# A change to a kernel

A Trainium2 kernel in raw Bass. Each change is traced through the code before it is run; then its result is given, and at the end why.

## The inputs

From the reference program:

~~~python
kernel_name = 'mk_flamingo_gated_d1_seqx_r4_2bcc33'
~~~

The reference program's inputs, by name, type and shape:

~~~text
x: float32 [8, 256, 512]
ctx_2048: float32 [8, 256, 512]
mask_Bx1x2048_fk1: float32 [8, 1, 512]
g_xattn: float32 [1]
g_ffn: float32 [1]
L0_xattn_Wq: float32 [256, 256]
L0_xattn_bq: float32 [256]
L0_xattn_Wk: float32 [256, 256]
L0_xattn_bk: float32 [256]
L0_xattn_Wv: float32 [256, 256]
L0_xattn_bv: float32 [256]
L0_ffn_Wr: float32 [32, 512]
L0_ffn_U: float32 [32, 512, 16]
L0_ffn_V: float32 [32, 16, 512]
L0_ffn_attr: float32 [32, 32]
L0_ffn_Wa: float32 [1, 32]
~~~

## The kernel

This version passes the check below. Parts that the changes do not touch are left out, as marked.

~~~python
import concourse.bass as bass
from concourse import mybir
from contextlib import ExitStack
F32 = mybir.dt.float32
F32R = mybir.dt.float32r
ALU = mybir.AluOpType
ACT = mybir.ActivationFunctionType
AX_X = mybir.AxisListType.X
B, C, T = 8, 256, 512
D = 16
HG = 4
NG = 4
NT = T // 128
NC = C // 128
# ... lines 15 to 36 left out
def build(nc, x, ctx_, mask, mask_cols, mask_quads, g_x, g_f, wqT, wkT, wvT, bq, bk, bv, wu, v2, attr, wa, out):
    with ExitStack() as st_:
# ... lines 39 to 50 left out
        wq_lo, wq_hi = sb("wq_lo", [128, NC, C], F32R), sb("wq_hi", [128, NC, C], F32R)
# ... lines 52 to 75 left out
        xn_hi, xn_lo = sb("xn_hi", [128, NC, T], F32R), sb("xn_lo", [128, NC, T], F32R)
# ... lines 77 to 146 left out
        def parts_of(b, ct, hi, lo, place):
            if isinstance(b, int) and b == 0 and ct == 1:
                return first_second_half[place:place + 2]
# ... lines 150 to 158 left out
        max_banks = st_.enter_context(nc.psum_tensor("max_banks", [128, 3, 512], F32))
        max_bank = [max_banks[:, i] for i in range(3)]
        exp_banks = st_.enter_context(nc.psum_tensor("exp_banks", [128, 2, 512], F32))
        pv_bank = bank("pv_bank")
        pair_banks = st_.enter_context(nc.psum_tensor("pair_banks", [128, 2, 512], F32))
        bankA, bankB = pair_banks[:, 0], pair_banks[:, 1]
# ... lines 165 to 192 left out
        q_proj, k_proj, v_proj = sem("q_proj"), sem("k_proj"), sem("v_proj")
# ... lines 194 to 201 left out
        xn_done, xn_hi_done, ctx_hi_done, h_done = (
            sem(n) for n in ("xn_done", "xn_hi_done", "ctx_hi_done", "h_done"))
        q_biased, k_biased, q_hi_done, k_hi_done = (
            sem(n) for n in ("q_biased", "k_biased", "q_hi_done", "k_hi_done"))
# ... lines 206 to 228 left out
        def wait_apart(eng, place, *waits):
            for s, value in waits:
                wait(eng, s, value)
            eng.memset(carrier[0:1, place:place + 1], 0.0)
# ... lines 233 to 239 left out
        def max_bank_of(g, u):
            return max_bank[MAX_BANKS[g * UNITS + u]]
# ... lines 242 to 473 left out
        def _(pool):
# ... lines 475 to 502 left out
            def low_xn(b, ct):
                pool.wait_ge(xn_hi_done, b * 2 + (ct + 1))
                low_part(pool, xn_lo[:, ct], x_sb[:, ct], xn_hi[:, ct], xn_split)
# ... lines 506 to 594 left out
            def mask_q(b, ct):
                pool.wait_ge(q_biased, b * 2 + (ct + 1))
# ... lines 597 to 739 left out
        def _(act):
# ... lines 741 to 750 left out
            def high_xn(b, ct):
                act.wait_ge(xn_done, b * 2 + (ct + 1))
                wait(act, q_proj, b * 2)
                act.activation(xn_hi[:, ct], x_sb[:, ct], ACT.Copy).then_inc(xn_hi_done, 1)
# ... lines 755 to 762 left out
            def bias_q(b, ct, bank=bankB):
# ... lines 764 to 768 left out
                act.activation(qf[:], bank[:], ACT.Identity, bias=bq_sb[:, ct:ct + 1], scale=0.25)\
                   .then_inc(q_biased, 1)
            def bias_k(b, ct, bank=bankB):
# ... lines 772 to 792 left out
            def copy_second_v(b):
                act.wait_ge(v_proj, b)
                wait(act, v_ready, b * NG)
                act.activation(v_biased[:, 2:4], bankB.rearrange("p (s c) -> p s c", s=2), ACT.Copy)\
# ... lines 797 to 819 left out
            high_weights(q_consts, 32, wq_sb, wq_hi[:], wq_hi_done)
            bias_k(0, 0, bankA)
# ... lines 822 to 831 left out
            bias_k(0, 1, bankA)
# ... lines 833 to 841 left out
            act.activation(first_max_T[:], bankA[0:2 * UNITS, 0:128], ACT.Copy).then_inc(first_max_copied, 1)
# ... lines 843 to 848 left out
            def body(b, first, last, inputs_left):
                hW, hX, hY = b * 2 - 2, b * 2 - 1, b * 2
                for n in range(SLOTS):
                    g, s = divmod(n, NT)
                    if n == 2 and first:
                        bias_q(b + 1, 0, bankA)
# ... lines 855 to 860 left out
                    if n == 7 and not last:
                        bias_q(b + 1, 1, bankA)
                        bias_k(b + 1, 1, bankB)
# ... lines 864 to 875 left out
                    if n == 14 and inputs_left:
                        bias_q(b + 2, 0, bankA)
                        bias_k(b + 2, 0, bankB)
# ... lines 879 to 881 left out
                    if n == 2 and first:
                        bias_k(b + 1, 0, bankB)
# ... lines 884 to 925 left out
            act.activation(zT[:], bankA[:], ACT.Copy).then_inc(zT_copied, 1)
            exp_scores(B * 2 - 1)
        @block.vector
        def _(dve):
# ... lines 930 to 998 left out
            def split_hT(h):
                dve.wait_ge(hT_hi_done, h + 1)
                dve.tensor_tensor(hT_lo[:], bankA[:], hT_hi[:].bitcast(F32), ALU.subtract).then_inc(hT_split, 1)
# ... lines 1002 to 1050 left out
            low_part(dve, xn_lo[:, 0], x_sb[:, 0], xn_hi[:, 0], xn_split)
# ... lines 1052 to 1054 left out
            low_part(dve, xn_lo[:, 1], x_sb[:, 1], xn_hi[:, 1], xn_split)
            dve.wait_ge(wq_hi_done, 1)
            low_part(dve, wq_lo[:], wq_sb, wq_hi[:], wq_split)
# ... lines 1058 to 1062 left out
            dve.wait_ge(q_biased, 1)
# ... lines 1064 to 1174 left out
            def last_hT(h):
                dve.wait_ge(h_T, h + 1)
                dve.wait_ge(ffn_in, h)
                dve.tensor_copy(hT_hi[:], bankA[:]).then_inc(hT_hi_done, 1)
                split_hT(h)
            def last_scores(h):
                dve.wait_ge(ffn_in, h + 1)
                dve.wait_ge(z_done, h)
                dve.tensor_copy(hU[:, PAD:PAD + E_], max_bank[0][:, 0:E_]).then_inc(hU_done, 1)
# ... lines 1184 to 1190 left out
            def last_z(h):
# ... lines 1192 to 1194 left out
                for bank, start, s0, s1 in ((max_bank[0], E_, 0, E_FIRST), (max_bank[1], 0, E_FIRST, E_)):
                    count = s1 - s0
                    dve.tensor_tensor(z[:, s0 * R:s1 * R].rearrange("p (s r) -> p s r", r=R),
                                      bank[:, start:start + count * R].rearrange("p (s r) -> p s r", r=R),
                                      gs[:, s0:s1].unsqueeze(2).to_broadcast([128, count, R]), ALU.mult)\
                       .then_inc(z_done, 1)
            def last_zT(h):
                dve.wait_ge(z_T, h + 1)
                dve.wait_ge(ffn_out, h)
                dve.tensor_copy(zT_hi[:], bankA[:]).then_inc(zT_hi_done, 1)
                dve.wait_ge(zT_hi_done, h + 1)
                dve.tensor_tensor(zT_lo[:], bankA[:], zT_hi[:].bitcast(F32), ALU.subtract).then_inc(zT_split, 1)
            def last_add(h):
                dve.wait_ge(ffn_out, h + 1)
                dve.wait_ge(y_stored, h * 16)
                dve.tensor_tensor(y[:], bankB[:], xp_last[:], ALU.add).then_inc(y_done, 1)
# ... lines 1211 to 1237 left out
        def _(pe):
            released = {"A": (z_done, 0), "B": (z_done, 0)}
            banks = {"A": bankA, "B": bankB}
# ... lines 1241 to 1269 left out
            def tiles(parts, count, cols=slice(None)):
                return [[t[:, c, cols] for c in range(count)] for t in parts]
            def column_tiles(parts):
                return [[t[:, k * 128:(k + 1) * 128] for k in range(NT)] for t in parts]
            def project_q(b, ct, name="B"):
                pe.wait_ge(xn_split, b * 2 + 2)
                take(name, q_biased, b * 2 + (ct + 1))
                product(banks[name][:], tiles((wq_hi, wq_lo), NC, slice(ct * 128, (ct + 1) * 128)),
                        tiles((xn_hi, xn_lo), NC), q_proj)
            def project_k(b, ct, name="B"):
                pe.wait_ge(ctx_split, b * 2 + 2)
                take(name, k_biased, b * 2 + (ct + 1))
                product((bankA if name == "A" else bankB)[:], tiles((wk_hi, wk_lo), NC, slice(ct * 128, (ct + 1) * 128)),
# ... lines 1283 to 1289 left out
            def project_qk(b, ct, phase):
                if phase == 0:
                    pe.wait_ge(xn_split, b * 2 + 2)
                    pe.wait_ge(ctx_split, b * 2 + 2)
                    take_pair((q_biased, b * 2 + ct + 1), (k_biased, b * 2 + ct + 1))
                cols = slice(ct * 128, (ct + 1) * 128)
                sides = (((wq_hi, wq_lo), (xn_hi, xn_lo)), ((wk_hi, wk_lo), (ctx_hi, ctx_lo)))
                terms = [(lambda i, rows, c=c, a=a: sides[i][0][a][rows, c, cols], lambda i, rows, c=c, r=r: sides[i][1][r][rows, c])
                         for c in range(NC) for a, r in ((0, 0), (0, 1), (1, 0))]
                row_tiles(phase, (bankA, bankB), terms, qk_half, b * 2 + ct - 1, (q_proj, k_proj))
# ... lines 1300 to 1325 left out
                    wait(pe, max_done, (b * NG + g) * UNITS + (v + 1 - max_bank_age(g, v)))
                    rows = slice(e * 64, e * 64 + K_MAX)
                    pe.matmul(max_bank_of(g, v)[:], qa[rows, g, p, tt * 128:(tt + 1) * 128], ka[rows, g, p],
                              start=True, stop=True).then_inc(max_logits, 1)
            def exp_pair(b, g, s, p, last):
                if s == 0 and p == 0:
                    pe.wait_ge(max_loaded[g], b * 32 + (32 if g else 64))
                n = g * NT + s
                pair = ((b * NG + g) * NT + s) * PAIRS + p
                if isinstance(b, int) and b == 0 and n == 0 and p == 0:
                    pe.wait_ge(v_biased_done, 2)
                if two_pairs(n - 1, last):
                    pe.wait_ge(exp_done, pair - 1)
                elif p and two_pairs(n, last):
                    pe.wait_ge(max_done, B * NG * UNITS)
                else:
                    wait(pe, exp_done, pair)
                banks = logit_banks(n, p, last)
                for e in range(2):
                    rows = slice(e * 64, e * 64 + K_EXP)
                    pe.matmul(banks[:, e], ka[rows, g, p, s * 128:(s + 1) * 128], qa[rows, g, p],
                              start=True, stop=True).then_inc(exp_logits, 1)
            def probs_v(b, g, s):
                G = b * NG + g
                pe.wait_ge(exp_done, (G * NT + s + 1) * PAIRS)
                if s == 0:
                    pe.wait_ge(v_ready, G + 1)
                    wait(pe, pv_T, G)
                for j in range(HG):
                    mm = pe.matmul(pv_bank[32 * j:32 * j + 32], v_ext[:, g, s, j], probs[:, s % 2, j],
                                   start=(s == 0), stop=(s == NT - 1), skip_group_check=True)
                mm.then_inc(pv_step, 1)
            def transpose4(dst, tiles, done):
                for k in range(NT):
                    mm = pe.transpose(dst[:, k * 128:(k + 1) * 128], tiles(k), ident[:])
                mm.then_inc(done, 1)
            def turn_rows(src, start, done):
                pe.matmul(pair_banks[:, 0, start:start + 64], wq_hi[0:64, 0, 0:128], wq_hi[0:64, 0, 0:64], start=True, stop=True)
                for k in range(NT):
                    for r in range(2):
                        rows = slice(r * 64, r * 64 + 64)
                        mm = pe.transpose(pair_banks[:, r, start + k * 64:start + (k + 1) * 64],
                                          src[rows, k * 128:(k + 1) * 128], ident[rows, rows])
                mm.then_inc(done, 1)
            def transpose_h(h):
                pe.wait_ge(h_done, h + 1)
                take_pair((hT_copied, h + 1))
                turn_rows(h_sb, 0, h_T)
            def transpose_z(h):
                pe.wait_ge(z_done, h + 1)
                take_pair((zT_copied, h + 1))
                turn_rows(z, HALF, z_T)
            def ffn_first(h, phase):
                if phase == 0:
                    pe.wait_ge(hT_split, h + 1)
                    pe.wait_ge(wu_split, NT)
                    take_pair((hU_done, h + 1))
                terms = [(lambda i, rows, k=k, a=a: a[rows, k * 128:(k + 1) * 128],
                          lambda i, rows, k=k, r=r: r[rows, k, i * FHALF:(i + 1) * FHALF])
                         for k in range(NT) for a, r in ((hT_hi, wu_hi), (hT_hi, wu_lo), (hT_lo, wu_hi))]
                row_tiles(phase, (bankA[:, 0:FHALF], bankB[:, 0:FHALF]), terms, ffn_first_half, h + 1, (ffn_in, None))
            def ffn_second(h, phase):
                if phase == 0:
                    pe.wait_ge(zT_split, h + 1)
                    pe.wait_ge(v2_split, NT)
                    take_pair((y_done, h + 1))
                terms = [(lambda i, rows, k=k, a=a: a[rows, k * 128:(k + 1) * 128],
                          lambda i, rows, k=k, r=r: r[rows, k, i * HALF:(i + 1) * HALF])
                         for k in range(NT) for a, r in ((zT_hi, v2_hi), (zT_hi, v2_lo), (zT_lo, v2_hi))]
                row_tiles(phase, (bankA[:, 0:HALF], bankB[:, 0:HALF]), terms, ffn_second_half, h + 1, (ffn_out, None))
            def low_last_product(dst, lhs, rhs, low_ready, done):
                (lhs_hi, lhs_lo), (rhs_hi, rhs_lo) = lhs, rhs
                count = len(lhs_hi)
                for k in range(count):
                    pe.matmul(dst, lhs_hi[k], rhs_hi[k], start=(k == 0), stop=False)
                    pe.matmul(dst, lhs_hi[k], rhs_lo[k], start=False, stop=False)
                pe.wait_ge(*low_ready)
                for k in range(count):
                    mm = pe.matmul(dst, lhs_lo[k], rhs_hi[k], start=False, stop=(k == count - 1))
                mm.then_inc(done, 1)
# ... lines 1406 to 1414 stand in the diff
                take("B", q_biased, 1)
                for n, (c, w, r) in enumerate(steps):
                    if n == 0:
                        pe.wait_ge(wq_hi_done, 1)
                    if n in (0, 2):
                        pe.wait_ge(xn_split, c + 1)
                    if n == 4:
                        pe.wait_ge(wq_split, 1)
                    mm = pe.matmul(bankB[:], w[:, c, 0:128], r[:, c], start=(n == 0), stop=(n == len(steps) - 1))
                mm.then_inc(q_proj, 1)
            pe.wait_ge(wk_split, 1)
            project_k(0, 0, "A")
            project_first_q()
            project_k(0, 1, "A")
            project_q(0, 1)
# ... lines 1430 to 1437 stand in the diff
            pe.transpose(bankA[0:2 * UNITS, 0:128], neg_max_parts[:].bitcast(F32), ident[:]).then_inc(first_max_turned, 1)
            for m in range(EARLY):
                max_pair(0, 1, m)
            pe.wait_ge(padded, 2)
            def body(b, first, last, inputs_left):
                hV, hW, hX, hY = b * 2 - 3, b * 2 - 2, b * 2 - 1, b * 2
                second = isinstance(b, int) and b == 1
                if first:
                    pair_free[:] = [(first_max_copied, 1), (q_biased, 2)]
                elif second:
                    pair_free[:] = [(hT_copied, 1)]
                else:
                    pair_free[:] = [(y_done, hV + 1)]
                for n in range(SLOTS):
                    g, s = divmod(n, NT)
                    maxima(b, n, 0, first, last)
                    exp_pair(b, g, s, 0, last)
                    if two_pairs(n, last):
                        exp_pair(b, g, s, 1, last)
                    if s or g or not first:
                        probs_v(*((b, g) if s else before(b, g)), (s - 1) % NT)
                    if n == 7 and not (first or last):
                        transpose_z(hW)
                    if n == 14 and not (first or last):
                        transpose_z(hX)
                    if not two_pairs(n, last):
                        maxima(b, n, 1, first, last)
                        exp_pair(b, g, s, 1, last)
                        maxima(b, n, 2, first, last)
                    if n in (0, 1) and first:
                        project_qk(b + 1, 0, n)
                    if n == 0 and not (first or second):
                        ffn_second(hV, 1)
                    if n in (1, 2) and not first:
                        ffn_first(hW, n - 1)
                    if n in (3, 4) and not last:
                        project_v(b + 1, n - 3)
                    if n in (5, 6) and not last:
                        project_qk(b + 1, 1, n - 5)
                    if n == 7 and not (first or last):
                        transpose_h(hX)
                    if n == 4 and last:
                        transpose_h(hX)
                    if n == 5 and last:
# ... lines 1482 to 1487 stand in the diff
                        ffn_second(hW, n - 8)
                    if n in (10, 11) and not (first or last):
                        ffn_first(hX, n - 10)
                    if n == 11 and last:
                        transpose_z(hX)
                    if n in (12, 13) and last:
                        ffn_first(hY, n - 12)
                    if n in (12, 13) and inputs_left:
                        project_qk(b + 2, 0, n - 12)
                    if n == 10 and last:
                        transpose_h(hY)
                    if n == 14 and not last:
                        transpose_h(hY)
                    if n in (14, 15) and last:
                        ffn_second(hX, n - 14)
                    if n == 15 and not (first or last):
                        ffn_second(hX, 0)
            batches(pe, body)
            h = B * 2 - 1
            probs_v(B - 1, NG - 1, NT - 1)
# ... lines 1508 to 1520 stand in the diff
            pe.wait_ge(zT_hi_done, h)
            z_hi, z_lo = column_tiles((zT_hi, zT_lo))
            terms = [(z_hi[k], v) for k in range(NT) for v in (v2_hi[:, k], v2_lo[:, k])]
            low_terms = [(z_lo[k], v2_hi[:, k]) for k in range(NT)]
            for n, (a, r) in enumerate(terms[:4]):
                pe.matmul(bankB, a, r, start=(n == 0), stop=False)
            pe.wait_ge(hT_hi_done, h + 1)
            for n in range(2):
                low_last_product(max_bank[n][:, 0:FHALF], column_tiles((hT_hi, hT_lo)),
                             tiles((wu_hi, wu_lo), NT, slice(n * FHALF, (n + 1) * FHALF)), (hT_split, h + 1), ffn_in)
            for a, r in terms[4:]:
                pe.matmul(bankB, a, r, start=False, stop=False)
            pe.wait_ge(zT_split, h)
            for n, (a, r) in enumerate(low_terms):
                mm = pe.matmul(bankB, a, r, start=False, stop=(n == NT - 1))
            mm.then_inc(ffn_out, 1)
            pe.wait_ge(z_done, h + 2)
            pe.wait_ge(hT_split, h + 1)
            transpose4(bankA, lambda k: z[:, k * 128:(k + 1) * 128], z_T)
            pe.wait_ge(zT_hi_done, h + 1)
            pe.wait_ge(exp_done, SLOTS * B * PAIRS)
            for n in range(2):
                low_last_product(exp_banks[:, n, 0:HALF], column_tiles((zT_hi, zT_lo)),
                             tiles((v2_hi, v2_lo), NT, slice(n * HALF, (n + 1) * HALF)), (zT_split, h + 1), ffn_out)
def kernel(**inputs):
    import numpy as np
    import concourse.bacc as bacc
    from concourse.bass_utils import run_bass_kernel_spmd
    a = {k: np.asarray(v) for k, v in inputs.items()}
    def column_tiles(v):
        return v.reshape(-1, 128).T
    def by_channel(v):
        return v.reshape(v.shape[:-1] + (NC, 128 // D, D)).swapaxes(-1, -2).reshape(v.shape)
    named = {
        "x": a["x"].reshape(B * C, T),
        "ctx": a["ctx_2048"].reshape(B * C, T),
        "mask": a["mask_Bx1x2048_fk1"],
        "mask_cols": column_tiles(a["mask_Bx1x2048_fk1"].reshape(-1)),
        "mask_quads": np.tile(a["mask_Bx1x2048_fk1"].reshape(-1, 32).T, (4, 1)),
        "g_x": a["g_xattn"],
        "g_f": a["g_ffn"],
        "wqT": by_channel(a["L0_xattn_Wq"].T),
        "wkT": by_channel(a["L0_xattn_Wk"].T),
        "wvT": a["L0_xattn_Wv"].T,
        "bq": column_tiles(by_channel(a["L0_xattn_bq"])),
        "bk": column_tiles(by_channel(a["L0_xattn_bk"])),
        "bv": a["L0_xattn_bv"],
        "wu": np.concatenate([a["L0_ffn_Wr"].T, a["L0_ffn_U"].transpose(1, 0, 2).reshape(T, E_ * R)], axis=1),
        "v2": a["L0_ffn_V"].reshape(E_ * R, T),
        "attr": a["L0_ffn_attr"],
        "wa": a["L0_ffn_Wa"],
    }
    nc = bacc.Bacc("TRN2", target_bir_lowering=False, num_devices=1)
    arrays, aps = {}, []
    for name, v in named.items():
        v = np.ascontiguousarray(v)
        arrays["in_" + name] = v
        aps.append(nc.dram_tensor("in_" + name, v.shape, mybir.dt.from_np(v.dtype), kind="ExternalInput").ap())
    out = nc.dram_tensor("out_0", (B * C, T), F32, kind="ExternalOutput").ap()
    build(nc, *aps, out)
    r = run_bass_kernel_spmd(nc, [arrays], core_ids=[0])
    return r.results[0]["out_0"].reshape(B, C, T)
~~~

## The check

Each version is built for the chip and then run in the instruction-level simulator with its race detector on. The run must end, and the outputs must be finite and agree with the reference within bounds. A version can fail by a data race, a semaphore race, a deadlock, NaN or inf, wrong values, a read of memory that it has not written, or a refusal by the build. The simulator fills memory that was never written with NaN and refuses most reads of bytes that still belong to an earlier tile.

## Change 1, to the kernel above

~~~diff
--- before.py
+++ after.py
@@ -1406,9 +1406,9 @@
             def maxima(b, n, i, first, last):
                 for mb, mg, m in max_share(b, n, i, first, last):
                     max_pair(mb, mg, m)
-            def keep_running(count):
+            def keep_running(count, place):
                 for n in range(count):
-                    pe.matmul(max_bank[2], wq_hi[:, 0, 0:128], xn_hi[:, 0], start=True, stop=True)
+                    pe.matmul(place, wq_hi[:, 0, 0:128], xn_hi[:, 0], start=True, stop=True)
             def project_first_q():
                 steps = [(c, w, r) for c in range(NC) for w, r in ((wq_hi, xn_hi), (wq_hi, xn_lo))]
                 steps += [(c, wq_lo, xn_hi) for c in range(NC)]
@@ -1430,8 +1430,11 @@
             pe.wait_ge(wv_split, 1)
             project_first_v(0)
             project_first_v(1)
+            pe.wait_ge(q_biased, 2)
             for m in range(PAIR_UNITS):
                 max_pair(0, 0, m)
+                if m >= 2:
+                    keep_running(1, bankB)
             pe.wait_ge(ident_ready, 7)
             pe.wait_ge(max_parts, 1)
             take("A", first_max_copied, 1)
@@ -1482,6 +1485,9 @@
                         transpose_z(hW)
                     if n in (6, 7) and last:
                         ffn_first(hX, n - 6)
+                    if n in (8, 9, 10, 11) and first:
+                        pe.wait_ge(q_biased, 4)
+                        keep_running(4, bankA)
                     if n in (8, 9) and not (first or last):
                         ffn_second(hW, n - 8)
                     if n in (8, 9) and last:
@@ -1508,13 +1514,13 @@
             pe.wait_ge(z_done, h)
             pe.wait_ge(y_done, h - 1)
             transpose4(bankA, lambda k: z[:, k * 128:(k + 1) * 128], z_T)
-            keep_running(3)
+            keep_running(3, max_bank[2])
             pe.wait_ge(pv_summed, B * NG)
-            keep_running(8)
+            keep_running(8, max_bank[2])
             pe.wait_ge(xp_done, h + 1)
-            keep_running(3)
+            keep_running(3, max_bank[2])
             pe.wait_ge(stats2_done, h + 1)
-            keep_running(4)
+            keep_running(4, max_bank[2])
             pe.wait_ge(h_done, h + 1)
             pe.wait_ge(zT_copied, h)
             transpose4(bankA, lambda k: h_sb[:, k * 128:(k + 1) * 128], h_T)
~~~

### Trace

1. The hunks in order.
   - (a) `keep_running(count)` becomes `keep_running(count, place)`; the destination is now a parameter, while the operands stay `wq_hi[:, 0, 0:128]` and `xn_hi[:, 0]`.
   - (b) The start-up gains `pe.wait_ge(q_biased, 2)` and, inside the `max_pair(0, 0, m)` loop for m >= 2, `keep_running(1, bankB)`.
   - (c) Slots 8 to 11 of the first body gain `pe.wait_ge(q_biased, 4)` and `keep_running(4, bankA)`.
   - (d) The four tail calls pass `max_bank[2]`, the old fixed destination.

2. Hunk (d) and operand legality. Each tail call passes the bank that was hard-wired before, and no other call without `place` is printed. `bankA` and `bankB` are `pair_banks[:, 0]` and `pair_banks[:, 1]`, each [128, 512] fp32. That is 2048 bytes, one bank. The stationary operand has 128 columns and `xn_hi[:, 0]` has 512 moving columns, so the output fits one bank exactly. The tail already writes `pe.matmul(bankB, a, r, ...)` with the same kind of AP. Legal, and no new storage is added.

3. Hunk (b), destination `bankB`. Could the filler overwrite a Q projection that ACT has not yet read? `project_first_q` and `project_q(0, 1)` both fill bankB. The readers are `bias_q` calls, default `bank=bankB`, each ending in `.then_inc(q_biased, 1)`. With two Q tiles for batch 0, `q_biased` reaches 2 only once both reads have completed, so the new wait orders these reads before the filler. The next printed PE use of the pair is `project_qk(1, 0, 0)` at slot 0, under `pair_free[:] = [(first_max_copied, 1), (q_biased, 2)]`, on the same engine and later in program order. `copy_second_v(b)` reads bankB only after `v_proj >= b`. The body of `project_first_v` is left out, so which bank it uses cannot be settled. The printed lines give no conflict on bankB.

4. Hunk (b), waits. Could the new wait hang? It needs the ACT `bias_q` of tile 1, which needs `project_q(0, 1)`, already issued on PE before it. No printed line makes that bias depend on a later PE instruction. Closed as far as shown.

5. Hunk (c), destination `bankA`. In the first body, slots 5 and 6 run `project_qk(1, 1, 0)` and `project_qk(1, 1, 1)`: Q into bankA, K into bankB. ACT reads bankA at its slot 7 with `bias_q(b + 1, 1, bankA)`. The count is 2 from batch 0, 1 from `bias_q(1, 0, bankA)` at slot 2, and 1 here: 4. So `pe.wait_ge(q_biased, 4)` puts that read before the first filler write. The next increment to 5 belongs to `bias_q(2, 0, bankA)` at slot 14, after `project_qk(2, 0)` at slots 12 and 13. With `first` true, `ffn_second(hW, ...)`, `ffn_first(hX, ...)` and `transpose_h(hX)` are skipped in slots 7 to 11, so bankA has no other printed user between. At slot 12 the projection overwrites it in PE program order, and the Trainium skill states that matmuls start and complete in program order. The bank itself closes.

6. Hunk (c), the operand `xn_hi[:, 0]`. Who rewrites it, and on what condition? The writer is
   `wait(act, q_proj, b * 2)` followed by `act.activation(xn_hi[:, ct], x_sb[:, ct], ACT.Copy).then_inc(xn_hi_done, 1)`
   in `high_xn`. For b = 2, ct = 0 the waits are `xn_done >= 5` and `q_proj >= 4`. `q_proj` counts Q projections: 2 for batch 0, the third at slots 0 and 1, the fourth when `project_qk(1, 1, 1)` ends at slot 6. From that moment ACT holds permission to overwrite `xn_hi[:, 0]`. Before the change it was sound, since slot 6 was the last PE reader of batch 1's normalized input.

7. The new readers come later: 4 matmuls in each of slots 8, 9, 10 and 11, 16 in all, each streaming `xn_hi[:, 0]`. None carries a `then_inc`, and the `q_proj` value ACT waits for was reached before all of them. Does something else order them against ACT's write? `xn_hi` has one copy, `[128, NC, T]`, with no batch index, so batch 2's write lands on the very bytes.

8. When must the batch 2 write happen? `project_qk(2, 0, 0)` at slot 12 begins with `pe.wait_ge(xn_split, b * 2 + 2)`, with b = 2: 6. `xn_split` reaches 6 after both low parts of batch 2, and `low_xn` itself waits `xn_hi_done >= 5` and `>= 6`. Hence ACT must finish both `high_xn(2, ·)` before PE can pass slot 12's projection. `inputs_left` holds in the first body, as batches remain. So the write falls after slot 6 of PE and before slot 12's projection, precisely the window of the fillers.

9. Could ACT's in-order queue put the write behind the fillers? ACT follows the exponents, and an exp of slot n waits on `exp_logits` from PE's slot n. A filler of slot 11 is followed by the `exp_logits` of slot 12, so ACT would have to call `high_xn(2, 0)` after waiting on slot 12's logits, just as PE stands waiting for `xn_split` 6 in that slot. The ACT lines placing the call are left out, so such late placement is not excluded outright. With any earlier placement, say slot 8 to 11, a filler of a later slot reads while ACT writes, and no semaphore runs from it to ACT. The explicit guard in `high_xn` is `q_proj`, and it does not cover these reads.

10. The same question at start-up. `high_xn(1, 0)` waits `q_proj >= 2`, reached at `project_q(0, 1)`, and hunk (b)'s fillers read `xn_hi[:, 0]` after it. If ACT calls it after the `first_max_T` copy, that copy's dependence on the PE transpose orders it; if before, a second unordered pair exists. The call's place is left out, so this one stays open.

11. Weighing. The banks are guarded by `q_biased` 2 and 4, and the values are discarded, so the output should stay right. The operand is not guarded: 16 reads of `xn_hi[:, 0]` in slots 8 to 11 stand after the `q_proj` 4 that releases ACT to overwrite it for batch 2. The forecast is a data race in SBUF between PE's filler reads and ACT's `xn_hi` write, with a pass only if the unseen placement on ACT happens to fall after slot 12's logits.

Verdict before the run: it fails with a data race (chance of passing: 17 in 100).

### Result

The version failed with a data race.

~~~text
RaceCondition: Single-core race (core 0)
WRITE(xn_hi) without proper synchronization with prior op READ(xn_hi) which is PE instruction #323, but this WRITE is only synchronized with PE instructions through #319.
Prior Instruction I-4729 :  PE Matmult out=[dt.float32@pair_banks_set:[[1024, 128], [1, 512]]] in=[dt.float32r@xn_hi_set:[[1024, 128], [1, 512]], dt.float32r@wq_hi_set:[[512, 128], [1, 128]]] start_tensor_calc=True stop_tensor_calc=True tile_size=(128, 128) tile_position=(0, 0) 
Current Instruction I-1894 : ACT Activation wait:S[q_proj]>=4 out=[dt.float32r@xn_hi_set:[[1024, 128], [1, 512]]] in=[dt.float32@x_sb_set:[[1024, 128], [1, 512]], 0, 1, 0] func=ActivationFunctionType.Copy  update:S[xn_hi_done]++1
~~~

## Trying a fix

Steps 6 to 8 found this: PE #323 is a filler reading `xn_hi`, and the ACT write waiting `q_proj` >= 4 is ordered only through PE #319. The filler needs an operand that is never rewritten; `wq_hi` in `keep_running` also covers step 10's start-up reads and adds no wait.

~~~diff
--- before.py
+++ after.py
@@ -1409,5 +1409,6 @@
             def keep_running(count, place):
                 for n in range(count):
-                    pe.matmul(place, wq_hi[:, 0, 0:128], xn_hi[:, 0], start=True, stop=True)
+                    for c in range(NC):
+                        pe.matmul(place[:, c * C:(c + 1) * C], wq_hi[:, 0, 0:128], wq_hi[:, c], start=True, stop=True)
             def project_first_q():
                 steps = [(c, w, r) for c in range(NC) for w, r in ((wq_hi, xn_hi), (wq_hi, xn_lo))]
~~~

The fillers no longer touch `xn_hi`, and `wq_hi` is complete before the first filler, since `project_first_q` waits for `wq_hi_done`. Two outputs of 256 columns still cover the 512 of one bank, so the bank hazards keep their guards, `q_biased` 2 and 4. The remaining risk is a hidden race on `bankA` or `bankB` through left-out lines, or a refused AP; both look small beside the fault removed. Chance of passing: 86 in 100.

The patched version passed the check.

The run confirms that the fillers can take `wq_hi` as moving operand without a reported race; the patched version was not run on a chip. The patch cures the fault: the conflicting read is gone and no order is added. It gives up the single 512-column matmul: each filler is now two of 256 columns, in the tail calls too.

## Why change 1 failed

The rule is that a write needs an ordering edge from every earlier read of the same bytes, and a semaphore gives that edge only for reads ordered before the increments it counts. It comes from the message, which asks for synchronization between the write and the prior read.

In the kernel before the change, `q_proj` counted the last reader of each batch, and the printed `keep_running` calls stood only in the tail.

On a chip the torn reads would feed only products in `bankA` that no printed line consumes, so only the checker appears to object; `row_tiles`, which fills `bankA` at slot 12, is left out. Not run on a chip.

The trace in hindsight. Steps 6 and 7 decided it, and they hold.

Step 3 is false in "The next printed PE use of the pair is `project_qk(1, 0, 0)`": the `pe.transpose(bankA[0:2 * UNITS, 0:128], ...)` comes first; the claim holds only for `bankB`.

Step 9 is false in "say slot 8 to 11, a filler of a later slot reads": after slot 11 no filler follows, and there the fillers of slot 11 itself would be unordered.

Step 9 left the ACT placement open; the message settles that it is too early. As to step 10's start-up doubt, the patched version no longer reads `xn_hi` there. Steps 3 and 4 rested partly on left-out lines.

To carry over. When filler matmuls are added only to keep the PE busy, check who rewrites their operands as well as their destination bank, and whether the semaphore that frees the operand counts the fillers.
